# A change to a kernel

A Trainium2 kernel in raw Bass. Each change is traced through the code before it is run; then its result is given, and at the end why.

## The inputs

From the reference program:

~~~python
kernel_name = 'mk_gnn_preln_d1_gnn_r8_3e21d9'
~~~

The reference program's inputs, by name, type and shape:

~~~text
x: float32 [12500, 256]
src: int32 [212500]
dst: int32 [212500]
edge_attr_64: float32 [212500, 64]
edge_weight: float32 [212500]
L0_gnn_w1: float32 [64, 256]
L0_gnn_b1: float32 [256]
L0_gnn_w2: float32 [256, 256]
L0_gnn_b2: float32 [256]
L0_gnn_ln_w: float32 [256]
L0_gnn_ln_b: float32 [256]
L0_gnn_wq: float32 [256, 256]
L0_gnn_bq: float32 [256]
L0_gnn_wk: float32 [256, 256]
L0_gnn_bk: float32 [256]
L0_gnn_wv: float32 [256, 256]
L0_gnn_bv: float32 [256]
L0_gnn_wo: float32 [256, 256]
L0_gnn_bo: float32 [256]
L0_gnn_gate: float32 [1]
~~~

## The kernel

This version passes the check below. Parts that the changes do not touch are left out, as marked.

~~~python
from contextlib import ExitStack
import concourse.bass as bass
from concourse import mybir
F32 = mybir.dt.float32
BF16 = mybir.dt.bfloat16
I16 = mybir.dt.int16
I32 = mybir.dt.int32
ALU = mybir.AluOpType
ACT = mybir.ActivationFunctionType
AX_X = mybir.AxisListType.X
P = 128
N = 12500
E = 212500
H = 256
NH, HD = 8, 32
NRBF = 64
EPS = 1e-5
BUCKETS = -(-N // P)
NPAD = BUCKETS * P
LAST_ROWS = N - (BUCKETS - 1) * P
SHIFT = 7
COLS = E // P
TAIL = E - COLS * P
GC = 8
GROUPS = -(-(COLS + 1) // GC)
CPAD = GROUPS * GC
BODY = 16
BODIES = GROUPS // BODY
LASTG = GROUPS - 1
LASTC = COLS - LASTG * GC
RING = 4
NOBUCKET = 200
CHUNKS = ((0, 1), (1, 3), (3, 7), (7, 11), (11, 13))
TMAX = 512
RB = 16
QB = 4
IDS = BUCKETS + 2
VBUCKETS = 62
PAIR_SHIFT = 12
PAIR = 1 << PAIR_SHIFT
NB = 9
BATCHES = -(-BUCKETS // NB)
LASTB = BUCKETS - (BATCHES - 1) * NB
TILE_SLOTS = (3, 4, 6, 7, 9, 10, 12, 13, 14)
UNIT = 2 * P
USHIFT = 8
DEPTH = 8
UNITS = -(-((E + BUCKETS * (UNIT - 1)) // UNIT) // DEPTH) * DEPTH
SLOTS = UNITS * UNIT
FULL = E // UNIT
REC = H + 4
R_CUT, R_DST, R_LOC = H, H + 1, H + 2
TAB = 3 * H
ZROWS = 16
ZPIECES = UNIT // ZROWS
KVDEPTH = 4
# ... lines 57 to 63 stand in the diff
QCHUNKS = BUCKETS // QC
QAHEAD = 4
def build(nc, x, src, dst, rbf, weight, w1, b1, w2, b2, ln_w, ln_b, wq, bq, wk, bk, wv, bv, wo, bo, gate, out):
    recs = nc.dram_tensor("records", [SLOTS, REC], F32).ap()
    table = nc.dram_tensor("kvx_table", [NPAD, TAB], F32).ap()
    queries = nc.dram_tensor("query_table", [NPAD, H], F32).ap()
    base = nc.dram_tensor("x_plus_h", [NPAD, H], F32).ap()
    with ExitStack() as ctx:
        def sb(name, shape, dt, stack=ctx):
            return stack.enter_context(nc.sbuf_tensor(name, shape, dt))
        def sem(name):
            return ctx.enter_context(nc.semaphore(name))
        ident = sb("ident", [P, P], F32)
        iota1 = sb("iota1", [P, P], F32)
        wos = sb("wos", [P, 2, H], F32)
        unit_bucket = sb("unit_bucket", [1, UNITS + 2 * DEPTH], I32)
        prep(nc, sem, x, src, dst, rbf, weight, w1, b1, w2, b2, ln_w, ln_b, wq, bq, wk, bk, wv, bv, wo, bo,
             gate, recs, table, queries, base, ident, iota1, wos, unit_bucket)
        aggr = sb("aggr", [P, BUCKETS + QLAG, H], F32)
        edges(nc, sem, recs, table, queries, ident, iota1, unit_bucket, aggr)
        finish(nc, sem, base, out, ident, wos, aggr)
def prep(nc, sem, x, src, dst, rbf, weight, w1, b1, w2, b2, ln_w, ln_b, wq, bq, wk, bk, wv, bv, wo, bo,
         gate, recs, table, queries, base, ident, iota1, wos, unit_bucket):
    with ExitStack() as st:
        def sb(name, shape, dt=F32):
            return st.enter_context(nc.sbuf_tensor(name, shape, dt))
        def ps(name, shape, dt=F32):
            return st.enter_context(nc.psum_tensor(name, shape, dt))
        bucket = sb("bucket", [P, CPAD], BF16)
        meta = sb("meta", [P, CPAD, 4])
        pos = sb("pos", [P, CPAD])
        eq = sb("eq", [P, 7, TMAX], BF16)
        ids = sb("ids", [P, IDS])
        tri_f = sb("tri_f", [P, P])
        ones_f = sb("ones_f", [P, P])
        count = sb("count", [P, BUCKETS])
        cut = sb("cut", [P, BUCKETS + 1])
        above = sb("above", [P, BUCKETS + 1])
        run = sb("run", [P, IDS])
        piece = sb("piece", [P, ZPIECES])
        last_unit = sb("last_unit", [BUCKETS, 1])
        last_piece = sb("last_piece", [BUCKETS, ZPIECES], I32)
        piece_f = sb("piece_f", [BUCKETS, ZPIECES])
        full_pieces = sb("full_pieces", [BUCKETS, 1])
        fill_f = sb("fill_f", [P, BUCKETS])
        both = sb("both", [P, VBUCKETS // 2])
        both_i = sb("both_i", [P, VBUCKETS // 2], I32)
        odd_i = sb("odd_i", [P, VBUCKETS // 2], I32)
        tri_inc = sb("tri_inc", [P, P], BF16)
        single = sb("single", [P, 2 * P - 1], BF16)
        zero98 = sb("zero98", [P, BUCKETS])
        units_i = sb("units_i", [P, BUCKETS], I32)
# ... lines 116 to 164 left out
        rT_ps = ps("rT_ps", [P, 4 * P])
        hid_ps = [ps(f"hid_ps{h}", [P, 4 * P]) for h in range(2)]
        w_ps = [ps(f"w_ps{k}", [P, 2, H]) for k in range(2)]
        tq_ps = ps("tq_ps", [P, 4 * P])
        kv_ps = ps("kv_ps", [P, 4 * P])
        cs_ps = ps("cs_ps", [P, TMAX])
# ... lines 171 to 186 left out
        def bodies(eng, body):
            for lo, hi in SEGMENTS:
                if hi - lo == 1:
                    body(lo, lo)
                else:
                    with eng.Fori(lo, hi) as i:
                        body(i, lo)
# ... lines 194 to 197 left out
        def _(sp):
            sp.wait_ge(s["filled"], 3)
            for to, of, loaded in ((src_i, src, "src_loaded"), (dst_i, dst, "edges_loaded"), (wgt, weight, "edges_loaded")):
                sp.dma_start(to[:, 0:COLS], of[0:COLS * P].rearrange("(p t) -> p t", p=P)).then_inc(s[loaded], 16)
                sp.dma_start(to[0:TAIL, COLS:COLS + 1], of[COLS * P:E].rearrange("(p t) -> p t", t=1)).then_inc(s[loaded], 16)
            for to, of in ((w1d[0:NRBF, :], w1), (w1d[NRBF:P, :], w1),
# ... lines 204 to 212 left out
                sp.dma_start(to, of).then_inc(s["params_loaded"], 16)
# ... lines 214 to 216 left out
            def load(g, q, turned):
                if turned is not None:
                    sp.wait_ge(s["rbf_turned"], turned)
                of = rbf_v[:, g * GC:(g + 1) * GC, :] if isinstance(g, int) else rbf_v[:, bass.ds(g * GC, GC), :]
# ... lines 221 to 224 left out
            with sp.Fori(1, GROUPS // RING - 1) as i:
# ... lines 226 to 234 left out
        def _(pool):
# ... lines 236 to 261 left out
            for c in range(ZPIECES):
                pool.indirect_dma_start(pieces, bass.IndirectOffsetOnAxis(ap=last_piece[:, c:c + 1], axis=0),
# ... lines 264 to 269 left out
            def scatter(g, k):
# ... lines 271 to 274 left out
                tail = isinstance(g, int) and g == LASTG
                for t in range(LASTC if tail else GC):
                    pool.indirect_dma_start(recs, bass.IndirectOffsetOnAxis(ap=slot_i[:, q, t:t + 1], axis=0),
                                            rows[:, q, t, :], None).then_inc(scattered[q], 16)
                if tail:
                    pool.indirect_dma_start(recs, bass.IndirectOffsetOnAxis(ap=slot_i[0:TAIL, q, LASTC:LASTC + 1], axis=0),
                                            rows[0:TAIL, q, LASTC, :], None).then_inc(s["tail_stored"], 16)
            def body(i, lo):
                for k in range(BODY):
                    if lo < BATCHES and k in (2, 10):
                        power(i, lo, (2, 10).index(k))
                    scatter(i * BODY + k, k)
            bodies(pool, body)
# ... lines 288 to 291 left out
        def _(dve):
# ... lines 293 to 300 left out
            dve.tensor_copy(bucket[:], bucket_i).then_inc(s["bucket_ready"], 1)
# ... lines 302 to 311 left out
            def tally(m, q):
                dve.scalar_tensor_tensor(equal[:, q * CPAD:(q + 1) * CPAD], pair, ids[:, bass.ds(m, 1)], worth, ALU.is_equal, ALU.mult,
                                         accum_out=both[:, bass.ds(m, 1)]).then_inc(s["tallied"], 1)
# ... lines 315 to 318 left out
            with dve.Fori(1, VBUCKETS // 4) as i:
# ... lines 320 to 352 left out
            def compare(b, m, chunk, nth):
                lo, hi = CHUNKS[chunk]
                if m == 0 and not (isinstance(nth, int) and nth == 0):
                    dve.wait_ge(s["settled"], nth)
                c0, T = lo * BODY * GC, (hi - lo) * BODY * GC
                dve.tensor_scalar(eq[:, m, 0:T], bucket[:, c0:c0 + T], ids[:, bass.ds(b, 1)], None, ALU.is_equal).then_inc(s["compared"], 1)
            def count_up(b, m, chunk, nth):
# ... lines 360 to 362 left out
                if not (isinstance(nth, int) and nth == 0):
                    dve.wait_ge(s["settled"], nth)
                dve.tensor_tensor_scan(cs_ps[:, 0:T], eq[:, m, 0:T], eq[:, m, 0:T], run[:, bass.ds(b, 1)], ALU.add, ALU.max).then_inc(s["scanned"], 1)
            def settle(b, m, chunk, nth):
# ... lines 367 to 371 left out
                dve.tensor_copy(run[:, bass.ds(b, 1)], cs_ps[:, T - 1:T]).then_inc(s["settled"], 1)
# ... lines 373 to 409 left out
            for k, of in enumerate((kv_ps, tq_ps)):
                dve.tensor_scalar(unit_bucket[:, LAG + 1 + k * HU:LAG + 1 + (k + 1) * HU], of[0:1, 0:HU], float(BUCKETS - 1), None, ALU.min)
            dve.memset(unit_bucket[:, 0:LAG + 1], 0)
            dve.memset(unit_bucket[:, LAG + 1 + UNITS:], 0).then_inc(s["unit_ready"], 1)
# ... lines 414 to 479 left out
            def body(i, lo):
                chunk = next((c + 1 for c, (a, b) in enumerate(CHUNKS) if a <= lo < b), None)
                begun, ended = CHUNKS[chunk - 1]
                each = -(-BUCKETS // (ended - begun))
                done = (0, BUCKETS, 2 * BUCKETS, 2 * BUCKETS + 100, 2 * BUCKETS + 200)[chunk - 1]
                done, own = done + (i - begun) * each, (i - begun) * each
                for k in range(BODY):
                    g = i * BODY + k
                    mine = range(each * k // BODY, each * (k + 1) // BODY) if chunk < len(CHUNKS) else range(0)
                    if 1 <= lo <= BATCHES:
                        finish_xn(i, lo, k)
                    for m, b in enumerate(mine):
                        compare(own + b, m, chunk, done + b)
                    if 1 <= lo <= BATCHES and k - 1 in TILE_SLOTS[:tiles_of(lo - 1)]:
                        tables(i, lo, TILE_SLOTS.index(k - 1))
                    for j in range(4):
                        q = k % RING
                        if j == 0 and not (lo == 0 and k < RING):
                            dve.wait_ge(scattered[q], (i * (BODY // RING) + k // RING) * (16 * GC))
                        dve.wait_ge(s["w_done"], g * 4 + j + 1)
                        dve.tensor_tensor(rows[:, q, 2 * j:2 * j + 2, 0:H], w_ps[j % 2][:], b2b[:].unsqueeze(1).to_broadcast([P, 2, H]), ALU.add).then_inc(s["w_out"], 1)
                        if 1 <= j <= len(mine):
                            settle(own + mine[j - 1], j - 1, chunk, done + mine[j - 1])
                        if j < len(mine):
                            count_up(own + mine[j], j, chunk, done + mine[j])
                    for m in range(3, len(mine)):
                        if m > 3:
                            count_up(own + mine[m], m, chunk, done + mine[m])
                        settle(own + mine[m], m, chunk, done + mine[m])
                    if lo < BATCHES:
                        prepare(i, lo, k)
            bodies(dve, body)
        @block.tensor
        def _(pe):
# ... lines 514 to 525 left out
            for k, to in enumerate((kv_ps, tq_ps)):
                m = pe.matmul(to[0:1, 0:HU], ones_f[0:BUCKETS, 0:1], unit_no[:, k * HU:(k + 1) * HU], start=True, stop=True)
            m.then_inc(s["units_found"], 1)
            pe.wait_ge(s["single_ready"], 1)
            for n in range(P // RB):
                pe.wait_ge(s["row_eq"], n + 1)
                for c in range(RB // QB):
                    if n:
                        pe.wait_ge(s["row_prod"], (n - 1) * (RB // QB) + c + 1)
                    pe.matmul(rank_ps[c][:, 0:QB * BUCKETS], tri_inc[:], eqT[:, n % 2, c * QB:(c + 1) * QB].rearrange("p r b -> p (r b)"),
                              start=True, stop=False, skip_group_check=True)
                    for r in range(QB):
                        p = n * RB + c * QB + r
                        m = pe.matmul(rank_ps[c][:, r * BUCKETS:(r + 1) * BUCKETS], ident[:, p:p + 1].to_broadcast([P, P]), run[:, 0:BUCKETS],
                                      start=False, stop=(r == QB - 1), skip_group_check=True)
                    m.then_inc(s["row_ranked"], 1)
                for r in range(RB):
                    p = n * RB + r
                    m = pe.matmul(cs_ps[:, 2 * P:2 * P + BUCKETS], single[:, P - 1 - p:2 * P - 1 - p], eqT[:, n % 2, r], start=(p == 0), stop=(p == P - 1), skip_group_check=True)
# ... lines 545 to 548 left out
            def turn(g, k, i, final):
                pe.wait_ge(rbf_loaded[k % RING], 16 * (GROUPS // RING + 1) if final else (i * (BODY // RING) + k // RING) * 16 + 16)
                if not (isinstance(g, int) and g == 0):
# ... lines 552 to 555 left out
            def hidden(g, k, c):
                if c == 0:
                    pe.wait_ge(s["rT_out"], g + 1)
                if not (isinstance(g, int) and g == 0 and c == 0):
# ... lines 560 to 564 left out
            def filters(g, k, j):
                if j == 0:
                    pe.wait_ge(s["hid_out"], g * 2 + 2)
                if not (isinstance(g, int) and g == 0 and j < 2):
                    pe.wait_ge(s["w_out"], g * 4 + j - 1)
                for h in range(2):
                    for c in range(2):
                        m = pe.matmul(w_ps[j % 2][:, h, :], hid[:, k % 2, c, h, j * P:(j + 1) * P], w2s[:, c, :],
                                      start=(h == 0 and c == 0), stop=(c == 1), skip_group_check=True)
# ... lines 574 to 602 left out
            def body(i, lo):
                end = lo == BODIES - 1
                for k in range(BODY):
                    g = i * BODY + k
                    t = TILE_SLOTS.index(k) if 1 <= lo <= BATCHES and k in TILE_SLOTS[:tiles_of(lo - 1)] else None
                    more, more2 = not (end and k + 1 >= BODY), not (end and k + 2 >= BODY)
                    if more:
                        hidden(g + 1, k + 1, 0)
                    filters(g, k, 0)
                    filters(g, k, 1)
                    if more:
                        hidden(g + 1, k + 1, 1)
                    if more2:
                        turn(g + 2, k + 2, i, end and k + 2 == BODY - 1)
                    if t is not None:
                        node_turn(i, lo, t)
                    filters(g, k, 2)
                    filters(g, k, 3)
                    if t is not None:
                        node_tables(i, lo, t)
            bodies(pe, body)
        @block.scalar
        def _(act):
            def load_x(batch, lo):
                n = tiles_of(lo)
                if lo < BATCHES - 1:
                    rows_x = x[batch * NB * P:(batch + 1) * NB * P, :] if isinstance(batch, int) else x[bass.ds(batch * (NB * P), NB * P), :]
# ... lines 630 to 637 left out
            def tally(b, q, n):
                if n is not None:
                    act.wait_ge(s["counted"], n)
                act.activation(tallied[:, q * CPAD:(q + 1) * CPAD], bucket[:], ACT.Sign, bias=cut[:, bass.ds(b, 1)],
                               accum_out=above[:, bass.ds(b, 1)]).then_inc(s["counted"], 1)
            for n in range(3):
                tally(VBUCKETS + n, n % 2, n - 1 if n >= 2 else None)
            with act.Fori(1, (BUCKETS - VBUCKETS) // 2) as i:
# ... lines 646 to 649 left out
            act.activation(wkvs[:, :, H:2 * H], wkvs[:, :, H:2 * H], ACT.Copy, scale=gate_b[:, 0:1]).then_inc(s["gated"], 1)
            act.activation(bkv_b[:, H:2 * H], bkv_b[:, H:2 * H], ACT.Copy, scale=gate_b[:, 0:1]).then_inc(s["gated"], 1)
            act.wait_ge(s["meta_ready"], 4)
            def evacuate(g, k):
                act.wait_ge(s["rbf_turned"], g + 1)
                if not (isinstance(g, int) and g < 2):
                    act.wait_ge(s["hid_done"], g * 2 - 2)
                act.activation(rT[:, k % 2, :], rT_ps[:], ACT.Copy).then_inc(s["rT_out"], 1)
            def silu(g, k, c):
                act.wait_ge(s["hid_done"], g * 2 + c + 1)
                if c == 0 and not (isinstance(g, int) and g < 2):
# ... lines 661 to 664 left out
            def place(g, k, i, lo):
# ... lines 666 to 668 left out
                act.activation(rows[:, q, :, H:REC], meta[:, bass.ds(g * GC, GC), :], ACT.Copy)
                act.activation(slot_i[:, q, :], pos[:, bass.ds(g * GC, GC)], ACT.Copy, bias=-1.0).then_inc(s["placed"], 1)
            def prepare(i, lo, k):
# ... lines 672 to 679 left out
                if k == 12:
                    act.wait_ge(s["base_done"], i + 1)
                    to = base[bass.ds(i * (NB * P), n * P), :].rearrange("(t p) f -> p t f", p=P)
                    act.dma_start(to, xg[:, 0:n, :]).then_inc(s["base_stored"], 16)
# ... lines 684 to 686 left out
                if k == 14:
                    act.wait_ge(s["small"], i * 10 + 10)
                if k in (14, 15):
                    for t in range(0, 5) if k == 14 else range(5, n):
                        act.activation(hg[:, t, :], hg[:, t, :], ACT.Identity, bias=nb[:, 1, t:t + 1], scale=rs[:, 1, t:t + 1]).then_inc(s["z_done"], 1)
            def store(i, lo):
                n = tiles_of(lo - 1)
                c = i * NB if lo < BATCHES else BUCKETS
                to = bass.ds((i - 1) * (NB * P), n * P)
                act.wait_ge(s["kv_out"], c)
                act.dma_start(table[to, :].rearrange("(t p) f -> p t f", p=P), kvx[:, 0:n, :]).then_inc(s["table_stored"], 16)
                act.wait_ge(s["q_out"], c)
                act.dma_start(queries[to, :].rearrange("(t p) f -> p t f", p=P), qf[:, 0:n, :]).then_inc(s["q_stored"], 16)
            evacuate(0, 0)
            silu(0, 0, 0)
            silu(0, 0, 1)
            evacuate(1, 1)
            settled = (0, BUCKETS, 2 * BUCKETS, 2 * BUCKETS + 100, 2 * BUCKETS + 200)
            def body(i, lo):
                end = lo == BODIES - 1
                for c, (begun, _) in enumerate(CHUNKS):
                    if lo == begun and c == 0:
                        act.wait_ge(s["first_placed"], 1)
                    elif lo == begun:
                        act.wait_ge(s["settled"], settled[c])
                for k in range(BODY):
                    g = i * BODY + k
                    t = TILE_SLOTS.index(k) if 1 <= lo <= BATCHES and k in TILE_SLOTS[:tiles_of(lo - 1)] else None
                    more, more2 = not (end and k + 1 >= BODY), not (end and k + 2 >= BODY)
                    if more:
                        silu(g + 1, k + 1, 0)
                    place(g, k, i, lo)
                    if more:
                        silu(g + 1, k + 1, 1)
                    if more2:
                        evacuate(g + 2, k + 2)
                    if t is not None:
                        act.wait_ge(s["xnt_ps"], (i - 1) * NB + t + 1)
                        act.activation(xnT[:].rearrange("p k e -> p (k e)"), tq_ps[:, 0:H], ACT.Copy).then_inc(s["xnt_sb"], 1)
                    if lo < BATCHES:
                        prepare(i, lo, k)
                    if k == BODY - 1 and 1 <= lo <= BATCHES:
                        store(i, lo)
            bodies(act, body)
            act.wait_ge(s["base_stored"], 16 * BATCHES)
            act.wait_ge(s["table_stored"], 16 * BATCHES)
            act.wait_ge(s["q_stored"], 16 * BATCHES)
def edges(nc, sem, recs, table, queries, ident, iota1, unit_bucket, aggr):
    with ExitStack() as st:
        def sb(name, shape, dt=F32):
            return st.enter_context(nc.sbuf_tensor(name, shape, dt))
        def ps(name, shape, dt=F32):
# ... lines 739 to 744 stand in the diff
        ohb = sb("uonehot_bf", [P, DEPTH, 2, P], BF16)
# ... lines 746 to 759 stand in the diff
            "qk_done", "phys_done", "scored", "weighted", "max_done", "exp_ready", "recip_done", "share_ready",
            "av_done", "ag_waited", "ag_done", "kept", "q_waited")}
        rec_in = [sem(f"u_rec_in{k}") for k in range(DEPTH)]
# ... lines 763 to 790 stand in the diff
        def behind(fn, n, u, k, i, first):
            if not (first and k < n):
                fn(u - n, (k - n) % DEPTH, i - (k < n), first)
        block = st.enter_context(nc.Block())
        @block.sync
        def _(sp):
            sp.dma_start(aggr[:, QLAG:QLAG + QC, :], q_v[:, 0:QC, :]).then_inc(q_in, 16)
            def ask(i, k):
# ... lines 799 to 805 stand in the diff
                    sp.wait_ge(s["cut_ready"], u - (DEPTH - 1))
                sp.dma_start(rec[:, k], rec_v[u] if isinstance(u, int) else rec_v[bass.ds(u, 1)].rearrange("a p j f -> p (a j) f")).then_inc(rec_in[k], 16)
                if first and k == DEPTH - 1:
                    sp.wait_ge(q_in, 16)
                    sp.dma_start(aggr[:, QLAG + QC:QLAG + QAHEAD * QC, :], q_v[:, QC:QAHEAD * QC, :]).then_inc(q_in, 16)
                    sp.wait_ge(q_in, 32)
                    sp.dma_start(aggr[:, QLAG + QAHEAD * QC:QLAG + (QAHEAD + 1) * QC, :], q_v[:, QAHEAD * QC:(QAHEAD + 1) * QC, :]).then_inc(q_in, 16)
            turns(sp, unit, ask)
        @block.gpsimd
        def _(pool):
            def gather(u, k, i, first):
                if first:
                    pool.wait_ge(s["blank"], u + 1)
                else:
                    pool.wait_ge(s["ag_done"], u - (DEPTH - 1))
                pool.wait_ge(s["dst_ready"], u + 1)
                pool.sem_inc(s["dst_waited"], 1)
                for j in range(2):
                    pool.indirect_dma_start(kvx[:, k, j, :], None, table,
                                            bass.IndirectOffsetOnAxis(ap=dst_i[:, k, j:j + 1], axis=0),
# ... lines 826 to 832 stand in the diff
        def _(act):
            def destinations(u, k, i, first):
                act.wait_ge(rec_in[k], i * 16 + 16)
# ... lines 836 to 844 stand in the diff
                    act.wait_ge(s["ag_done"], u - (DEPTH - 1))
                for j in range(2):
                    m = act.activation(ohc[:, k, j, :], ohb[:, k, j, :], ACT.Copy, scale=rec[:, k, j, R_CUT:R_CUT + 1])
                m.then_inc(s["cut_ready"], 1)
            def share(u, k, i, first):
                act.wait_ge(s["recip_done"], u + 1)
                for j in range(2):
                    m = act.activation(oh[:, k, j, :], ohb[:, k, j, :], ACT.Copy, scale=rc[:, k % 2, j:j + 1])
                m.then_inc(s["share_ready"], 1)
            def exponent(u, k, i, first):
                q = k % 2
                act.wait_ge(s["max_done"], u + 1)
                if not (first and k < 2):
                    act.wait_ge(s["av_done"], u - 1)
                for j in range(2):
                    m = act.activation(ex[:, q, j, :], sc[:, q, j, :], ACT.Exp, bias=mx[:, q, j:j + 1], accum_out=sm[:, q, j:j + 1])
                m.then_inc(s["exp_ready"], 1)
            def keep(u, b):
                if isinstance(u, int) and u == 0:
                    act.wait_ge(s["zeroed"], 2)
                else:
                    act.wait_ge(s["ag_done"], u)
                    act.wait_ge(s["kept"], u)
                act.activation(aggr[:, bass.ds(b, 1), :].rearrange("p a f -> p (a f)"), bank(b + (BANKS - 1)), ACT.Copy).then_inc(s["kept"], 1)
            for k in range(GATHER_AHEAD):
                destinations(k, k, 0, True)
# ... lines 871 to 885 stand in the diff
                if not (first and k < LAG):
                    keep(u - LAG, bucket_of[k])
            turns(act, unit)
            share(UNITS - 2, DEPTH - 2, TURNS - 1, False)
            share(UNITS - 1, DEPTH - 1, TURNS - 1, False)
            _, rest = nc.values_load_multi_w_load_instructions(unit_bucket[0:1, UNITS + 1:UNITS + 1 + DEPTH], engines=[mybir.EngineType.Activation], min_val=0, max_val=BUCKETS - 1,
                        skip_runtime_bounds_check_because="the table was clamped to the last bucket where it was written")
            for n in range(LAG):
                keep(UNITS - LAG + n, rest[n])
            act.wait_ge(s["ag_done"], UNITS)
            act.activation(aggr[:, QLAG + BUCKETS - 1, :], ag_ps[:, (BUCKETS - 1) % BANKS, 0:H], ACT.Copy).then_inc(s["kept"], 1)
        @block.tensor
        def _(pe):
            def turn(u, k, i, first):
                pe.wait_ge(s["onehot_ready"], u + 1)
                if not (first and k < 2):
                    pe.wait_ge(s["ohT_ready"], u - 1)
# ... lines 903 to 920 stand in the diff
                pe.matmul(ag_ps[:, 0, 0:H] if former is None else bank(former + 1), zeros_bf[:, 0:P], zeros_bf[:], start=True, stop=True, skip_group_check=True)
                to = bank(b)
                for j in range(2):
                    pe.matmul(to, ohc[:, k, j, :], kvx[:, k, j, 2 * H:3 * H], start=False, stop=False, skip_group_check=True)
                pe.wait_ge(s["av_done"], u + 1)
                pe.wait_ge(s["share_ready"], u + 1)
                for j in range(2):
                    m = pe.matmul(to, oh[:, k, j, :], kvx[:, k, j, H:2 * H], start=False, stop=(j == 1), skip_group_check=True)
                m.then_inc(s["ag_done"], 1)
# ... lines 930 to 948 stand in the diff
                if k == DEPTH - 2:
                    pe.wait_ge(q_in, i * 16 + 32)
                    pe.sem_inc(s["q_waited"], 1)
                elif k is None:
                    pe.wait_ge(q_in, ASKING * 16 + 32)
                    pe.sem_inc(s["q_waited"], 1)
            turns(pe, unit, asked)
            _, rest = nc.values_load_multi_w_load_instructions(unit_bucket[0:1, UNITS:UNITS + DEPTH], engines=[mybir.EngineType.PE], min_val=0, max_val=BUCKETS - 1,
                        skip_runtime_bounds_check_because="the table was clamped to the last bucket where it was written")
            for n in range(LAG):
                aggregate(UNITS - LAG + n, DEPTH - LAG + n, rest[n], rest[n + 1], False)
        @block.vector
        def _(dve):
            def select(u, k, i, first):
                dve.wait_ge(rec_in[k], i * 16 + 16)
                if not first:
                    dve.wait_ge(s["cut_ready"], u - (DEPTH - 1))
                    dve.wait_ge(s["share_ready"], u - (DEPTH - 1))
                    dve.wait_ge(s["turned"], u - (DEPTH - 1))
# ... lines 968 to 975 stand in the diff
            def physical(u, k, i, first):
                dve.tensor_tensor(kvx[:, k, :, 2 * H:3 * H], rec[:, k, :, 0:H], kvx[:, k, :, 2 * H:3 * H], ALU.mult).then_inc(s["phys_done"], 1)
            def score(u, k, i, first):
                q = k % 2
                dve.wait_ge(s["qk_done"], u + 1)
                if not (first and k < 2):
                    dve.wait_ge(s["exp_ready"], u - 1)
                dve.tensor_reduce(sc[:, q], kvx[:, k, :, 0:H].rearrange("p j (h d) -> p j h d", h=NH), AX_X, ALU.add).then_inc(s["scored"], 1)
            def weigh(u, k, i, first):
                q = k % 2
                dve.wait_ge(s["scored"], u + 1)
                dve.scalar_tensor_tensor(sc[:, q], sc[:, q], float(HD) ** -0.5, rec[:, k, :, R_CUT:R_CUT + 1].to_broadcast([P, 2, NH]), ALU.mult, ALU.mult).then_inc(s["weighted"], 1)
            def maximum(u, k, i, first):
                q = k % 2
                dve.wait_ge(s["weighted"], u + 1)
                dve.tensor_reduce(mx[:, q], sc[:, q], AX_X, ALU.max, negate=True).then_inc(s["max_done"], 1)
            def invert(u, k, i, first):
                q = k % 2
                dve.wait_ge(s["exp_ready"], u + 1)
                if not (first and k < 2):
                    dve.wait_ge(s["share_ready"], u - 1)
                dve.reciprocal(rc[:, q], sm[:, q]).then_inc(s["recip_done"], 1)
            def attend(u, k, i, first):
                q = k % 2
                dve.wait_ge(s["exp_ready"], u + 1)
                dve.tensor_tensor(kvx[:, k, :, H:2 * H].rearrange("p j (h d) -> p j h d", h=NH),
                                  kvx[:, k, :, H:2 * H].rearrange("p j (h d) -> p j h d", h=NH),
                                  ex[:, q].unsqueeze(3).to_broadcast([P, 2, NH, HD]), ALU.mult).then_inc(s["av_done"], 1)
            dve.tensor_copy(ident_bf[:], ident[:]).then_inc(s["narrow"], 1)
            dve.tensor_copy(iota_bf[:], iota1[:]).then_inc(s["narrow"], 1)
            for k in range(GATHER_AHEAD):
                dve.memset(kvx[:, k], 0.0).then_inc(s["blank"], 1)
            dve.wait_ge(s["narrow"], 2)
            for k in range(SELECT_AHEAD):
                select(k, k, 0, True)
            dve.memset(zeros_bf[:], 0.0).then_inc(s["zeroed"], 1)
# ... lines 1012 to 1019 stand in the diff
                behind(invert, 1, u, k, i, first)
                weigh(u, k, i, first)
                maximum(u, k, i, first)
                behind(attend, 1, u, k, i, first)
            turns(dve, unit)
            U = UNITS
            before = (U - 1, DEPTH - 1, TURNS - 1, False)
            invert(*before)
            attend(*before)
def finish(nc, sem, base, out, ident, wos, aggr):
    with ExitStack() as st:
        def sb(name, shape, dt=F32):
            return st.enter_context(nc.sbuf_tensor(name, shape, dt))
        def ps(name, shape, dt=F32):
            return st.enter_context(nc.psum_tensor(name, shape, dt))
        ag = sb("fag", [P, 2, NG, H])
        agT = sb("fagT", [P, 2, 2, P])
        bs = sb("fbase", [P, 2, NG, H])
        ot = sb("fout", [P, 2, NG, H])
        t_ps = [ps(f"ft_ps{k}", [P, 4, P]) for k in range(2)]
        o_ps = [ps(f"fo_ps{k}", [P, 512]) for k in range(2)]
        s = {n: sem("f_" + n) for n in ("copied", "turned", "turned_out", "projected", "summed")}
        base_in = [sem(f"f_base_in{k}") for k in range(2)]
        stored = [sem(f"f_stored{k}") for k in range(2)]
        base_v = base.rearrange("(g t p) f -> g p t f", t=NG, p=P)
        out_v = out[0:(NGROUPS - 1) * NG * P, :].rearrange("(g t p) f -> g p t f", t=NG, p=P)
        PAIRS = NGROUPS // 2
        block = st.enter_context(nc.Block())
        def pairs(eng, body):
            for q in range(2):
                body(q, q, 0, True, False)
            with eng.Fori(1, PAIRS - 1) as i:
                for q in range(2):
                    body(i * 2 + q, q, i, False, False)
            for q in range(2):
                body(NGROUPS - 2 + q, q, PAIRS - 1, False, True)
        @block.sync
        def _(sp):
            def store(g, q):
                sp.wait_ge(s["summed"], g * NG + NG)
                to = out_v[g] if isinstance(g, int) else out_v[bass.ds(g, 1)].rearrange("a p t f -> p (a t) f")
                sp.dma_start(to, ot[:, q]).then_inc(stored[q], 16)
            def group(g, q, i, first, last):
                if not first:
                    store(g - 2, q)
                of = base_v[g] if isinstance(g, int) else base_v[bass.ds(g, 1)].rearrange("a p t f -> p (a t) f")
                sp.dma_start(bs[:, q], of).then_inc(base_in[q], 16)
            pairs(sp, group)
            store(NGROUPS - 2, 0)
            sp.wait_ge(s["summed"], BUCKETS)
            whole = (BUCKETS - 1) * P
            sp.dma_start(out[(NGROUPS - 1) * NG * P:whole, :].rearrange("(t p) f -> p t f", p=P), ot[:, 1, 0:NG - 1, :]).then_inc(stored[1], 16)
# ... lines 1072 to 1075 left out
        def _(act):
            def group(g, q, i, first, last):
                for t in range(NG):
# ... lines 1079 to 1082 left out
                    act.activation(agT[:, b], t_ps[b][:, 0:2, :], ACT.Copy).then_inc(s["turned_out"], 1)
            pairs(act, group)
        @block.tensor
        def _(pe):
# ... lines 1087 to 1095 left out
            def group(g, q, i, first, last):
                if first and q == 0:
                    transposed(0, 0, 0, True)
                for t in range(NG):
# ... lines 1100 to 1102 left out
                    elif not (last and q == 1):
# ... lines 1104 to 1112 left out
        def _(dve):
            def copy(g, q, first):
                if not first:
                    dve.wait_ge(s["turned"], g * NG - NG)
                of = aggr[:, QLAG + g * NG:QLAG + (g + 1) * NG, :] if isinstance(g, int) else aggr[:, bass.ds(g * NG + QLAG, NG), :]
                dve.tensor_copy(ag[:, q], of).then_inc(s["copied"], 1)
            def group(g, q, i, first, last):
                if first and q == 0:
                    copy(0, 0, True)
                if not (last and q == 1):
# ... lines 1123 to 1149 left out
~~~

## The check

Each version is built for the chip and then run in the instruction-level simulator with its race detector on. The run must end, and the outputs must be finite and agree with the reference within bounds. A version can fail by a data race, a semaphore race, a deadlock, NaN or inf, wrong values, a read of memory that it has not written, or a refusal by the build. The simulator fills memory that was never written with NaN and refuses most reads of bytes that still belong to an earlier tile. The race detector takes semaphore waits and drains, with what follows from them, as order. Queue order serves between TensorE's matmuls and transposes, except in the row-tile case below; on another engine it does not order a compute instruction's write after an earlier compute instruction's read, whatever the distance. It also counts as data races, when nothing orders them, two engines on one PSUM bank and 32-partition quadrant, reads included; two matmuls from different row tiles of one tiling mode into one bank and quadrant; and two Pool instructions in which different Q7 cores both read or both write the same 16 partitions, the cores being counted from each operand's start partition. A wait on an engine's compute instruction covers its earlier compute instructions. Most reads of SBUF or PSUM bytes last written under another tensor's name are refused, padding included.

## Change 1, to the kernel above

~~~diff
--- before.py
+++ after.py
@@ -57,7 +57,7 @@
 MDEPTH = 4
 LAG = 3
 QLAG = 1
-BANKS = 4
+BANKS = 3
 NG = 7
 NGROUPS = BUCKETS // NG
 QC = 7
@@ -739,6 +739,7 @@
             return st.enter_context(nc.psum_tensor(name, shape, dt))
         rec = sb("urec", [P, DEPTH, 2, REC])
         dst_i = sb("udst", [P, DEPTH, 2], I32)
+        TURNED, QBUF, QUERY_AHEAD = 4, 3, 2
         zeros_bf = sb("uzeros_bf", [P, H], BF16)
         kvx = sb("ukvx", [P, DEPTH, 2, TAB])
         iota_bf = sb("uiota_bf", [P, P], BF16)
@@ -746,14 +747,14 @@
         ident_bf = sb("uident_bf", [P, P], BF16)
         oh = sb("uonehot", [P, DEPTH, 2, P])
         ohc = sb("uonehot_cut", [P, DEPTH, 2, P])
-        ohT = sb("uonehotT", [P, 2, 2, P])
+        ohT = sb("uonehotT", [P, TURNED, 2, P])
         sc = sb("uscores", [P, 2, 2, NH])
         mx = sb("umax", [P, 2, 2])
         ex = sb("uexp", [P, 2, 2, NH])
         sm = sb("usum", [P, 2, 2])
         rc = sb("urecip", [P, 2, 2])
         turn_ps = [ps(f"turn_ps{k}", [P, 4, P], BF16) for k in range(2)]
-        q_ps = [ps(f"uq_ps{k}", [P, 2, H]) for k in range(2)]
+        q_ps = [ps(f"uq_ps{k}", [P, 2, H]) for k in range(QBUF)]
         ag_ps = ps("ag_ps", [P, BANKS, 512])
         s = {n: sem("u_" + n) for n in (
             "zeroed", "narrow", "blank", "dst_ready", "dst_waited", "onehot_ready", "cut_ready", "turned", "ohT_ready", "qe_done",
@@ -763,28 +764,31 @@
         q_in = sem("u_q_in")
         kvx_in = [sem(f"u_kvx_in{k}") for k in range(DEPTH)]
         TURNS = UNITS // DEPTH
-        GATHER_AHEAD, SELECT_AHEAD, TURN_AHEAD = 5, 4, 2
+        GATHER_AHEAD, SELECT_AHEAD, CUT_AHEAD, TURN_AHEAD = 5, 5, 2, 4
         rec_v = recs.rearrange("(u p j) f -> u p j f", p=P, j=2)
         q_v = queries.rearrange("(b p) f -> p b f", p=P)
         ASKING = QCHUNKS - QAHEAD
+        assert (ASKING - 1) % QBUF == 0 and (TURNS - 1 - ASKING) % QBUF == 0 and (TURNS - 2) % QBUF == 0
         def bank(number):
-            return ag_ps[:, bass.ds(nc.s_assert_within(number & (BANKS - 1), 0, BANKS - 1, skip_runtime_bounds_check_because="the mask leaves no more"), 1), 0:H].rearrange("p a f -> p (a f)")
+            return ag_ps[:, bass.ds(nc.s_assert_within(number % BANKS, 0, BANKS - 1, skip_runtime_bounds_check_because="a remainder is no more"), 1), 0:H].rearrange("p a f -> p (a f)")
         def turns(eng, body, asking=None):
             for k in range(DEPTH):
-                body(k, k, 0, True, False)
+                body(k, k, 0, True, False, k % QBUF)
             begin = 1
             if asking is not None:
-                with eng.Fori(1, ASKING) as i:
-                    for k in range(DEPTH):
-                        asking(i, k)
-                        body(i * DEPTH + k, k, i, False, False)
+                with eng.Fori(0, (ASKING - 1) // QBUF) as i:
+                    for n in range(QBUF):
+                        for k in range(DEPTH):
+                            asking(i * QBUF + (n + 1), k)
+                            body(i * (QBUF * DEPTH) + (n + 1) * DEPTH + k, k, i * QBUF + (n + 1), False, False, ((n + 1) * DEPTH + k) % QBUF)
                 begin = ASKING
                 asking(ASKING, None)
-            with eng.Fori(begin, TURNS - 1) as i:
-                for k in range(DEPTH):
-                    body(i * DEPTH + k, k, i, False, False)
+            with eng.Fori(0, (TURNS - 1 - begin) // QBUF) as i:
+                for n in range(QBUF):
+                    for k in range(DEPTH):
+                        body(i * (QBUF * DEPTH) + (begin + n) * DEPTH + k, k, i * QBUF + (begin + n), False, False, ((begin + n) * DEPTH + k) % QBUF)
             for k in range(DEPTH):
-                body((TURNS - 1) * DEPTH + k, k, TURNS - 1, False, True)
+                body((TURNS - 1) * DEPTH + k, k, TURNS - 1, False, True, ((TURNS - 1) * DEPTH + k) % QBUF)
         def ahead(fn, n, u, k, i, first, last):
             if not (last and k + n >= DEPTH):
                 fn(u + n, (k + n) % DEPTH, i + (k + n) // DEPTH, first and k + n < DEPTH)
@@ -799,7 +803,7 @@
                 if k == 0:
                     sp.wait_ge(q_in, i * 16 + 32)
                     sp.dma_start(aggr[:, bass.ds(i * QC + (QLAG + QAHEAD * QC), QC), :], q_v[:, bass.ds(i * QC + QAHEAD * QC, QC), :]).then_inc(q_in, 16)
-            def unit(u, k, i, first, last):
+            def unit(u, k, i, first, last, q):
                 if not first:
                     sp.wait_ge(s["phys_done"], u - (DEPTH - 1))
                     sp.wait_ge(s["weighted"], u - (DEPTH - 1))
@@ -826,7 +830,7 @@
                                             bounds_check=NPAD - 1, oob_is_err=False).then_inc(kvx_in[k], 16)
             for k in range(GATHER_AHEAD):
                 gather(k, k, 0, True)
-            def unit(u, k, i, first, last):
+            def unit(u, k, i, first, last, q):
                 ahead(gather, GATHER_AHEAD, u, k, i, first, last)
             turns(pool, unit)
         @block.scalar
@@ -836,9 +840,9 @@
                 act.activation(dst_i[:, k, :], rec[:, k, :, R_DST], ACT.Copy, bias=-1.0).then_inc(s["dst_ready"], 1)
             def evacuate(u, k, i, first):
                 act.wait_ge(s["turned"], u + 1)
-                if not (first and k < 2):
-                    act.wait_ge(s["qe_done"], u - 1)
-                act.activation(ohT[:, k % 2], turn_ps[k % 2][:, 0:2, :], ACT.Copy).then_inc(s["ohT_ready"], 1)
+                if not (first and k < TURNED):
+                    act.wait_ge(s["qe_done"], u - (TURNED - 1))
+                act.activation(ohT[:, k % TURNED], turn_ps[k % 2][:, 0:2, :], ACT.Copy).then_inc(s["ohT_ready"], 1)
             def cut_off(u, k, i, first):
                 act.wait_ge(s["onehot_ready"], u + 1)
                 if not first:
@@ -871,15 +875,16 @@
             bucket_of = [None] * DEPTH
             for k in range(TURN_AHEAD):
                 evacuate(k, k, 0, True)
-                cut_off(k, k, 0, True)
-            def unit(u, k, i, first, last):
+                if k < CUT_AHEAD:
+                    cut_off(k, k, 0, True)
+            def unit(u, k, i, first, last, q):
                 if k == 0:
                     _, bucket_of[:] = nc.values_load_multi_w_load_instructions(
                         unit_bucket[0:1, 1:DEPTH + 1] if first else unit_bucket[0:1, bass.ds(u + 1, DEPTH)],
                         engines=[mybir.EngineType.Activation], min_val=0, max_val=BUCKETS - 1,
                         skip_runtime_bounds_check_because="the table was clamped to the last bucket where it was written")
                 ahead(evacuate, TURN_AHEAD, u, k, i, first, last)
-                ahead(cut_off, TURN_AHEAD, u, k, i, first, last)
+                ahead(cut_off, CUT_AHEAD, u, k, i, first, last)
                 ahead(destinations, GATHER_AHEAD, u, k, i, first, last)
                 behind(share, 2, u, k, i, first)
                 exponent(u, k, i, first)
@@ -903,18 +908,18 @@
                 for j in range(2):
                     m = pe.transpose(turn_ps[k % 2][:, j, :], ohb[:, k, j, :], ident_bf[:])
                 m.then_inc(s["turned"], 1)
-            def query(u, k, b, first):
+            def query(u, k, q, b, first):
                 pe.wait_ge(s["ohT_ready"], u + 1)
-                if not (first and k < 2):
-                    pe.wait_ge(s["qk_done"], u - 1)
+                if not (first and k < QBUF):
+                    pe.wait_ge(s["qk_done"], u - (QBUF - 1))
                 for j in range(2):
-                    m = pe.matmul(q_ps[k % 2][:, j, :], ohT[:, k % 2, j, :], aggr[:, bass.ds(b + QLAG, 1), :].rearrange("p a f -> p (a f)"), start=(j == 0), stop=True, skip_group_check=True)
+                    m = pe.matmul(q_ps[q][:, j, :], ohT[:, k % TURNED, j, :], aggr[:, bass.ds(b + QLAG, 1), :].rearrange("p a f -> p (a f)"), start=(j == 0), stop=True, skip_group_check=True)
                 m.then_inc(s["qe_done"], 1)
             def aggregate(u, k, former, b, begin):
                 if isinstance(u, int) and u == 0:
                     pe.wait_ge(s["zeroed"], 2)
-                elif not (isinstance(u, int) and u < 3):
-                    pe.wait_ge(s["kept"], u - 2)
+                elif not (isinstance(u, int) and u < 2):
+                    pe.wait_ge(s["kept"], u - 1)
                 pe.wait_ge(s["cut_ready"], u + 1)
                 pe.wait_ge(s["phys_done"], u + 1)
                 pe.sem_inc(s["ag_waited"], 1)
@@ -930,19 +935,22 @@
             for k in range(TURN_AHEAD):
                 turn(k, k, 0, True)
             pe.wait_ge(q_in, 16)
-            query(0, 0, 0, True)
-            near = [None] * (DEPTH + LAG + 2)
-            def unit(u, k, i, first, last):
+            query(0, 0, 0, 0, True)
+            _, near = nc.values_load_multi_w_load_instructions(unit_bucket[0:1, LAG + 1:LAG + 3], engines=[mybir.EngineType.PE], min_val=0, max_val=BUCKETS - 1,
+                        skip_runtime_bounds_check_because="the table was clamped to the last bucket where it was written")
+            query(1, 1, 1, near[1], True)
+            near = [None] * (DEPTH + LAG + 3)
+            def unit(u, k, i, first, last, q):
                 ahead(turn, TURN_AHEAD, u, k, i, first, last)
                 if k == 0:
                     _, near[:] = nc.values_load_multi_w_load_instructions(
-                        unit_bucket[0:1, 0:DEPTH + LAG + 2] if first else unit_bucket[0:1, bass.ds(u, DEPTH + LAG + 2)],
+                        unit_bucket[0:1, 0:DEPTH + LAG + 3] if first else unit_bucket[0:1, bass.ds(u, DEPTH + LAG + 3)],
                         engines=[mybir.EngineType.PE], min_val=0, max_val=BUCKETS - 1,
                         skip_runtime_bounds_check_because="the table was clamped to the last bucket where it was written")
-                if first and k == QC - 2:
+                if first and k == QC - QUERY_AHEAD:
                     pe.wait_ge(q_in, 32)
-                if not (last and k + 1 >= DEPTH):
-                    query(u + 1, (k + 1) % DEPTH, near[k + LAG + 2], first and k + 1 < DEPTH)
+                if not (last and k + QUERY_AHEAD >= DEPTH):
+                    query(u + QUERY_AHEAD, (k + QUERY_AHEAD) % DEPTH, (q + QUERY_AHEAD) % QBUF, near[k + LAG + 1 + QUERY_AHEAD], first and k + QUERY_AHEAD < DEPTH)
                 if not (first and k < LAG):
                     aggregate(u - LAG, (k - LAG) % DEPTH, None if first and k == LAG else near[k], near[k + 1], first)
             def asked(i, k):
@@ -968,8 +976,7 @@
                 for j in range(2):
                     m = dve.tensor_scalar(ohb[:, k, j, :], iota_bf[:], rec[:, k, j, R_LOC:R_LOC + 1], None, ALU.is_equal)
                 m.then_inc(s["onehot_ready"], 1)
-            def query_key(u, k, i, first):
-                q = k % 2
+            def query_key(u, k, i, q):
                 dve.wait_ge(s["qe_done"], u + 1)
                 dve.wait_ge(kvx_in[k], i * 32 + 32)
                 dve.tensor_tensor(kvx[:, k, :, 0:H], q_ps[q][:], kvx[:, k, :, 0:H], ALU.mult).then_inc(s["qk_done"], 1)
@@ -1012,8 +1019,8 @@
             dve.memset(ag_ps[:], 0.0).then_inc(s["zeroed"], 1)
             for k in range(GATHER_AHEAD, DEPTH):
                 dve.memset(kvx[:, k], 0.0).then_inc(s["blank"], 1)
-            def unit(u, k, i, first, last):
-                query_key(u, k, i, first)
+            def unit(u, k, i, first, last, q):
+                query_key(u, k, i, q)
                 physical(u, k, i, first)
                 ahead(select, SELECT_AHEAD, u, k, i, first, last)
                 score(u, k, i, first)
~~~

### Trace

**Step 1. Hunks in order.**
- `BANKS` 4 → 3: `ag_ps` has three 2 KiB banks.
- `TURNED, QBUF, QUERY_AHEAD = 4, 3, 2`: new constants.
- `ohT` goes from 2 to 4 slots; `q_ps` from 2 to 3 tensors.
- `SELECT_AHEAD` 4 → 5, `TURN_AHEAD` 2 → 4, new `CUT_AHEAD` 2; an assertion.
- `bank()` uses `% BANKS` instead of a mask.
- `turns` unrolls its loops by 3 and passes `q`.
- `unit` signatures take `q` on SP, Pool, Act, PE and DVE.
- `evacuate`: waits `qe_done` at `u - 3`, slot `k % 4`.
- Act prologue: four evacuations, two cut-offs.
- `query`: `q_ps[q]`, waits `qk_done` at `u - 2`; it runs two units ahead.
- `aggregate`: waits `kept` at `u - 1`, from u = 2.
- PE loads two bucket values early; `near` grows to 14.
- `query_key` takes `q`.

**Step 2. Constants and loops.** BUCKETS = 98. (212500 + 98·255)/256 rounds up to 928, so UNITS = 928 and TURNS = 116. QCHUNKS = 14, so ASKING = 10. The assertion gives 9 % 3 = 0, 105 % 3 = 0 and 114 % 3 = 0. The asking loop has i = 0..2 and n = 0..2, turns 1 to 9; then 35 trips give turns 10 to 114. Engines without `asking` take 38 trips, turns 1 to 114. Unit numbers are `i * 24 + (begin + n) * 8 + k`; since 24 % 3 = 0, the Python value `q` equals u % 3 on every trip. Last turn: u = 920 + k, q = (2 + k) % 3, again u % 3. No unit is skipped or repeated.

**Step 3. Space.** PSUM: two `turn_ps` (1 KiB of data, at most a bank each), three `q_ps` of 2·256·4 = 2048 bytes, and three banks of `ag_ps`: at most 8. It was 2 + 2 + 4 before. In SBUF `ohT` grows by 2048 bytes; the large tensors (`aggr` 101376, `kvx` 49152, `rec` 16640, `oh` and `ohc` 8192 each, `ohb` 4096, `ohT` 4096) and the small ones total about 200000 bytes, roughly 12 KiB under the usable size. It fits.

**Step 4. Three accumulation banks: does a clear hit a bank still being read?** `aggregate(u)` clears `bank(former + 1)` and adds into `bank(b)`. `keep(u, b)` reads `bank(b + 2)`, which is bucket b − 1 modulo 3, after `ag_done >= u`. Beside `aggregate(u)`, the writes are b or b + 1 and the read b − 1: distinct. Beside `aggregate(u + 1)`, the writes reach at most b + 1, still distinct. `aggregate(u + 2)` may clear b + 2, the very bank that `keep(u)` reads. Its wait is `kept >= (u + 2) - 1 = u + 1`, which is met only by `keep(u)`. That is exactly enough. For u = 0 the clear is bank 0 and `keep(0)` reads bank 2, which the DVE memset wrote; for u = 1 writes fall in banks 0 and 1; u = 2 waits for `kept >= 1`. The last bucket is read from `(BUCKETS - 1) % BANKS` = 1, and `bank(97)` is 1 too.

Clearing with `start=True` affects the whole bank's bits, as the Trainium skill's PSUM page states, but each bucket owns a bank, so no open sum is touched.

**Step 5. Query PSUM.** `query(u)` overwrites the buffer used by u − 3 and waits `qk_done >= u - 2`, so `query_key(u - 3)` has completed. Units 0 to 2 need no wait, as `first and k < QBUF` says. Unit 8 is called with first False and waits for 6. PE writes `(q + 2) % 3` and DVE reads `q_ps[q]` for its own unit: both are u % 3. Each buffer is a bank of its own, so PE and DVE collide nowhere. The second half runs without `start` onto cleared bits in disjoint columns and overwrites.

**Step 6. Transposed one-hots.** `evacuate(u)` writes slot u % 4 and waits `qe_done >= u - 3`, so `query(u - 4)` is finished. `turn(u)` reuses `turn_ps[u % 2]` and still waits `ohT_ready >= u - 1`, covering `evacuate(u - 2)`. `select(u)` at distance 5 waits `cut_ready`, `share_ready` and `turned` at u − 7, covering all three readers of that `ohb` slot at u − 8.

**Step 7. Bucket lookup.** Entry LAG + 1 + u of `unit_bucket` belongs to unit u. The early load takes entries 4 and 5, so `near[1]` is unit 1. In `unit`, `near[k + 6]` is entry u + 6, unit u + 2: right. The largest index is 7 + 6 = 13 of 14. The last turn reads 920 to 933, inside the 944 entries, whose tail is set by `dve.memset(unit_bucket[:, LAG + 1 + UNITS:], 0)`. `aggregate` keeps `near[k]` and `near[k + 1]`, which are units u − 4 and u − 3.

**Step 8. Are queries loaded when read one unit earlier?** `query(0)` to `query(6)` run after `q_in >= 16`, which holds buckets 0 to 6; a unit's bucket number cannot exceed its own while each bucket has edges. `query(7)` follows the wait at k = 5 for 32. Before turn i + 1's wait at k = 6, queries reach unit 8i + 15, and the 7(i + 4) loaded buckets suffice for i up to 9 even at one bucket per unit. After turn 9 `asking(ASKING, None)` waits for all of them. `keep(u)` overwrites the queries of bucket b − 1 only after `ag_done >= u`; every query of that bucket precedes `aggregate(u - 1)` on PE.

**Step 9. Deadlock?** Writing v for a turn of `unit`:
- PE(v): `turn(v + 4)` needs `select(v + 4)` from DVE(v − 1) and `evacuate(v + 2)` from Act(v − 2). `query(v + 2)` needs `query_key(v - 1)`, DVE(v − 1). `aggregate(v - 3)` needs `keep(v - 5)`, Act(v − 2), and `share(v - 3)`, Act(v − 1).
- Act(v): `evacuate(v + 4)` needs the turn at the head of PE(v) and `query(v)` from PE(v − 2); `exponent(v)` needs DVE(v); `keep(v - 3)` needs PE(v − 1).
- DVE(v): `query_key(v)` needs PE(v − 2); `select(v + 5)` needs `share(v - 3)`, Act(v − 1); `invert` and `attend` need Act(v − 1).

No path returns to its start. In the prologue PE `turn(2)` and `turn(3)` need evacuations 0 and 1, which Act issues before evacuations 2 and 3. SP's load for `select(v + 5)` needs `phys_done >= v - 2`, already past. At the end `keep(925)` to `keep(927)` need `ag_done` up to 927, and `aggregate(927)` needs `kept >= 926`, given by `keep(925)`: they alternate and drain.

**Step 10. Semaphores.** `q_in` remains serial: SP waits for each value before its next transfer. The other changed waits are on single-engine counters. `rec_in` and `kvx_in` keep their reuse guards.

**Step 11. Builder.** `number % BANKS` on a register value, and more register loads from the unrolled `turns`, depend on how the builder lowers a remainder and reuses registers. The Trainium skill does not say; no printed line shows a refusal.

**Step 12. Weighing.** No fault was found. The riskiest access is the clear of `bank(former + 1)` against `keep` with only three banks; `pe.wait_ge(s["kept"], u - 1)` closes it exactly. The remaining risk is the builder's treatment of the remainder. The forecast is that the version will pass.

Verdict before the run: it passes the check (chance of passing: 84 in 100).

### Result

The version passed the check.

## Why change 1 passed

A near version failed with a data race:

~~~text
PsumBankConflict: PSUM bank conflict (core 0): Activation READ(turn_ps) and the earlier PE WRITE(turn_ps) both use PSUM bank 0, partitions 0-31, and nothing orders them: the earlier instruction is PE instruction #5880 and engine Activation is only synchronized with PE instructions through #5878.
Prior Instruction I-22524 :  PE Matmult out=[dt.bfloat16@turn_ps_set+384:[[1024, 128], [1, 128]]] in=[dt.bfloat16@uident_bf_set:[[128, 128], [1, 128]], dt.bfloat16@uonehot_bf_set+384:[[2048, 128], [1, 128]]] start_tensor_calc=True stop_tensor_calc=True is_transpose=True tile_size=(128, 128) tile_position=(0, 0)  update:S[u_turned]++1
[cut]
~~~

From that version to this one (the hunks that bear on the fault; 3 others are left out):

~~~diff
--- before.py
+++ after.py
@@ -754,5 +754,5 @@
         sm = sb("usum", [P, 2, 2])
         rc = sb("urecip", [P, 2, 2])
-        turn_ps = ps("turn_ps", [P, TURNED, 2, P], BF16)
+        turn_ps = [ps(f"turn_ps{k}", [P, 4, P], BF16) for k in range(2)]
         q_ps = [ps(f"uq_ps{k}", [P, 2, H]) for k in range(QBUF)]
         ag_ps = ps("ag_ps", [P, BANKS, 512])
@@ -843,5 +843,5 @@
                 if not (first and k < TURNED):
                     act.wait_ge(s["qe_done"], u - (TURNED - 1))
-                act.activation(ohT[:, k % TURNED], turn_ps[:, k % TURNED], ACT.Copy).then_inc(s["ohT_ready"], 1)
+                act.activation(ohT[:, k % TURNED], turn_ps[k % 2][:, 0:2, :], ACT.Copy).then_inc(s["ohT_ready"], 1)
             def cut_off(u, k, i, first):
                 act.wait_ge(s["onehot_ready"], u + 1)
@@ -904,8 +904,8 @@
             def turn(u, k, i, first):
                 pe.wait_ge(s["onehot_ready"], u + 1)
-                if not (first and k < TURNED):
-                    pe.wait_ge(s["ohT_ready"], u - (TURNED - 1))
+                if not (first and k < 2):
+                    pe.wait_ge(s["ohT_ready"], u - 1)
                 for j in range(2):
-                    m = pe.transpose(turn_ps[:, k % TURNED, j, :], ohb[:, k, j, :], ident_bf[:])
+                    m = pe.transpose(turn_ps[k % 2][:, j, :], ohb[:, k, j, :], ident_bf[:])
                 m.then_inc(s["turned"], 1)
             def query(u, k, q, b, first):
~~~

The easiest break is the transpose buffer. With `TURN_AHEAD` at 4, PE runs `turn(u)` while Activation may still evacuate unit u − 1. The wait `pe.wait_ge(s["ohT_ready"], u - 1)` covers only `evacuate(u - 2)`, so the two units need different PSUM banks. `turn_ps = [ps(f"turn_ps{k}", [P, 4, P], BF16) for k in range(2)]`, indexed `k % 2`, gives them two tensors. The pass implies that these lie in different banks, since nothing else orders that pair.

The near version held `[P, TURNED, 2, P]` in one tensor: 4·2·128·2 = 2048 bytes, exactly one bank. Its slots did not overlap and its wait guarded slot reuse only. The message names the write at element 384, which is slot 1, j = 1 (256 + 128); its operand `uonehot_bf_set+384` is k = 1, so it is likely unit 1. Activation was synchronized through #5878 and the write is #5880; the read is likely `evacuate(0)`, which waits for `turned` of 1.

The rule is from the check, and the PSUM page agrees: two engines must not use one bank and quadrant unordered, even at disjoint columns, reads included.

The other tight place is three accumulation banks. `aggregate(u + 2)` may clear the bank that `keep(u)` reads; `pe.wait_ge(s["kept"], u - 1)` orders it exactly.

The trace in hindsight. Step 4 decided the three-bank question and its count holds: `aggregate(u + 2)` waits for u + 1, which `keep(u)` supplies. Steps 5 to 9 also recount correctly.

The gap is the hazard that the near version hit. Step 3 says only "at most a bank each" and step 6 checks reuse of `turn_ps[u % 2]`. Neither asks whether `turn(u)` and `evacuate(u - 1)`, which may overlap, sit in different banks. The outcome was reached with that risk left open.

Step 11 rested on unknown builder behaviour; the pass settles that `number % BANKS` and the added register loads are accepted here. The pass settles nothing about the chip.

To carry over. When a PSUM buffer shared by PE and Activation is deepened or its producer runs further ahead, compute which 2 KiB bank each slot occupies: a wait that guards slot reuse does not order a write beside a read of another slot in the same bank.
